# A change to a kernel

A Trainium2 kernel in raw Bass. Each change is traced through the code before it is run; then its result is given, and at the end why.

## The inputs

From the reference program:

~~~python
kernel_name = 'mk_conv_preact_d1_conv_nchw96_1f175a'
_drawn_inputs = setup_inputs
def setup_inputs(seed: int = 0):
    np.random.seed(seed)
    _w = jnp.asarray
    def _rec_inputs():
        import jax
        import jax.numpy as jnp
        _gk = jax.random.key(seed)
        x = -0.0002221 + 1 * jax.random.normal(jax.random.fold_in(_gk, 1), (4, 96, 256, 256), jnp.float32)
        return x
    x = _rec_inputs()
    def _L0_conv_setup():
        import jax, jax.numpy as jnp
        import numpy as np
        from jax import lax
        DIM = 96
        HID = int(DIM * 2.0)
        C2 = HID * 2
        P = 8
        B, H, W = (4, 256, 256)
        def _dwconv(x, w):
            return lax.conv_general_dilated(x, w, window_strides=(1, 1), padding='SAME', feature_group_count=x.shape[1], dimension_numbers=('NCHW', 'OIHW', 'NCHW'))
        key = jax.random.key(seed)
        ks = jax.random.split(key, 7)
        x = jax.random.normal(ks[0], (B, DIM, H, W), dtype=jnp.float32)
        w_in = jax.random.normal(ks[1], (C2, DIM), dtype=jnp.float32) * (1.0 / np.sqrt(DIM))
        w_dw = jax.random.normal(ks[2], (C2, 1, 3, 3), dtype=jnp.float32) * (1.0 / 3.0)
        w_dw3 = jax.random.normal(ks[3], (HID, 1, 3, 3), dtype=jnp.float32) * (1.0 / 3.0)
        w_dw5 = jax.random.normal(ks[4], (HID, 1, 5, 5), dtype=jnp.float32) * (1.0 / 5.0)
        fft_filt = jnp.ones((C2, 1, 1, P, P // 2 + 1), dtype=jnp.float32)
        w_out = jax.random.normal(ks[5], (DIM, HID), dtype=jnp.float32) * (1.0 / np.sqrt(HID))
        return {'x': x, 'w_in': w_in, 'w_dw': w_dw, 'w_dw3': w_dw3, 'w_dw5': w_dw5, 'fft_filt': fft_filt, 'w_out': w_out}
    _L0_conv_all = _L0_conv_setup()
    _L0_conv_in = {k: v for k, v in _L0_conv_all.items() if k in ('w_in', 'w_dw', 'w_dw3', 'w_dw5', 'fft_filt', 'w_out', )}
    del _L0_conv_all
    return {
        "x": x,
        "L0_conv_w_in": _L0_conv_in["w_in"],
        "L0_conv_w_dw": _L0_conv_in["w_dw"],
        "L0_conv_w_dw3": _L0_conv_in["w_dw3"],
        "L0_conv_w_dw5": _L0_conv_in["w_dw5"],
        "L0_conv_fft_filt": _L0_conv_in["fft_filt"],
        "L0_conv_w_out": _L0_conv_in["w_out"],
    }
def setup_inputs(seed=0):
    import zlib
    import numpy as np
    out = dict(_drawn_inputs(seed))
    spreads = {'L0_conv_fft_filt': (1.0, 0.2)}
    factors = {}
    for name, (base, spread) in spreads.items():
        noise = np.random.default_rng([zlib.crc32(name.encode()), seed]).standard_normal(out[name].shape)
        drawn = base * np.exp(spread * noise) if base else spread * noise
        out[name] = jnp.asarray(drawn.astype(out[name].dtype))
    for name, factor in factors.items():
        out[name] = (out[name] * factor).astype(out[name].dtype)
    return out
~~~

## The kernel

This version passes the check below. Parts that the changes do not touch are left out, as marked.

~~~python
from contextlib import ExitStack
import concourse.bass as bass
from concourse import mybir
F32 = mybir.dt.float32
F32R = mybir.dt.float32r
ALU = mybir.AluOpType
AF = mybir.ActivationFunctionType
B, DIM, H, W = 4, 96, 256, 256
HID = 2 * DIM
C2 = 2 * HID
PIX = H * W
P8 = 8
BR = H // P8
MC = W // P8
TJ = W // 16
OFF = 3
ROWPIX = P8 * W
CT = C2 // 128
NIDX = 14
TROW = NIDX + 8
ZT = 16
TAB = ZT * 2 * P8 * TROW
WIN = (2 * P8 - 1) * TROW + NIDX
XTAB = ZT * 2 * P8 * 4
KTAB = 15 * 16
KWIN = 7 * 16 + 8
NE = 11
NCOL = NIDX + 4
TILES = B * BR * TJ
TILES2 = B * BR * MC
EPS = 1e-5
EDGE = [(0, 4), (0, 3), (2, 1), (2, 0)]
def wait(eng, sem, value):
    if not isinstance(value, int) or value > 0:
        eng.wait_ge(sem, value)
def over(eng, n, body):
    body(0)
    with eng.Fori(1, n) as i:
        body(i)
def dram(tensor, offset, dims):
    return bass.AP(tensor.tensor, offset, dims)
def stage_a(nc, io, keep, scratch):
    CH = 2048
    NCH = PIX // CH
    RING = 4
    with ExitStack() as ctx:
        sb = lambda name, shape: ctx.enter_context(nc.sbuf_tensor(name, shape, F32))
        sem = lambda name: ctx.enter_context(nc.semaphore(name))
        ps = ctx.enter_context(nc.psum_tensor("psA", [128, 8, 512], F32))
# ... lines 50 to 79 left out
        g_in = sem("g_in")
# ... lines 81 to 89 left out
        @block.sync
        def _(sp):
            for dst, src in ((keep["ident"][:], io["ident"]), (keep["xmask"][:], io["xmask"]),
                             (dft[:], io["dft"]), (group[:], io["group"]), (wout[:], io["w_out"]),
                             (win[:], io["w_in"].rearrange("(t p) c -> p t c", p=128)),
                             (filt[:], io["filt"].rearrange("(t p) a b u v -> p t (a b u v)", p=128)),
                             (w1[:], io["w_dw"].rearrange("(t p) a u v -> p t (a u v)", p=128))):
                sp.dma_start(dst, src).then_inc(params, 16)
            sp.wait_ge(w2_clear, 1)
            w3 = io["w_dw3"].rearrange("o a u v -> o (a u) v")
            w5 = io["w_dw5"].rearrange("o a u v -> o (a u v)")
            mid = w2[:].rearrange("p t (u v) -> p t u v", u=5)[:, :, 1:4, 1:4]
            sp.dma_start(mid[:, 0], w3[0:128]).then_inc(w2_in, 16)
            sp.dma_start(mid[0:64, 1], w3[128:192]).then_inc(w2_in, 16)
            sp.dma_start(w2[64:128, 1], w5[0:64]).then_inc(w2_in, 16)
            sp.dma_start(w2[:, 2], w5[64:192]).then_inc(w2_in, 16)
            def load(img, q):
                for k in range(RING):
                    n = img * (NCH) + q * RING + k
                    wait(sp, x_used, n - (RING - 1))
                    sp.dma_start(xs[:, k], dram(io["x"], img * (DIM * PIX) + (q * RING + k) * CH, [[PIX, DIM], [1, CH]])
                                 ).then_inc(x_in[k], 16)
            for img in range(B):
                over(sp, NCH // RING, lambda q, img=img: load(img, q))
        @block.vector
        def _(v):
            def chain(ins):
                chain.n += 1
                ins.then_inc(vchain, 1)
                v.wait_ge(vchain, chain.n)
            chain.n = 0
            v.memset(w2[:], 0.0).then_inc(w2_clear, 1)
            def chunk_stats(img, q):
                for k in range(RING):
                    v.wait_ge(x_in[k], (img * (NCH // RING) + q + 1) * 16)
                    for j in range(CH // 512):
                        at = (q * RING + k) * (CH // 512) + j
                        ins = v.bn_stats(stats[:, at, :] if isinstance(at, int) else stats[:, bass.ds(at, 1), :],
                                         xs[:, k, j * 512:(j + 1) * 512])
                    ins.then_inc(x_used, 1)
            for img in range(B):
                if img:
                    v.wait_ge(aggr, img)
                over(v, NCH // RING, lambda q, img=img: chunk_stats(img, q))
                v.wait_ge(x_used, NCH * (img + 1))
                v.bn_aggr(mv[:, img, :], stats[:].rearrange("p a b -> p (a b)")).then_inc(aggr, 1)
            mg, dev, dv2, vin, ve, sd, r, t1, t2, t3 = (small[:, k, :] for k in range(10))
            v.wait_ge(g_mean, 1)
            chain(v.tensor_copy(mg, ps[0:DIM, 5, 0:B]))
            chain(v.tensor_tensor(dev, mv[:, :, 0], mg, ALU.subtract))
            chain(v.tensor_tensor(dv2, dev, dev, ALU.mult))
            v.tensor_tensor(vin, dv2, mv[:, :, 1], ALU.add).then_inc(g_in, 1)
            v.wait_ge(g_var, 1)
            v.tensor_scalar(ve, ps[0:DIM, 6, 0:B], EPS, None, ALU.add).then_inc(var_eps, 1)
            v.wait_ge(root, 1)
            chain(v.reciprocal(r, sd))
            v.wait_ge(var_eps, 1)
            chain(v.tensor_tensor(t1, r, r, ALU.mult))
            chain(v.tensor_tensor(t2, t1, ve, ALU.mult))
            chain(v.tensor_scalar(t3, t2, -0.5, 1.5, ALU.mult, ALU.add))
            chain(v.tensor_tensor(keep["scale"][:], r, t3, ALU.mult))
            chain(v.tensor_tensor(dev, mg, keep["scale"][:], ALU.mult))
            v.tensor_scalar(keep["shift"][:], dev, -1.0, None, ALU.mult)
        @block.tensor
        def _(pe):
            pe.wait_ge(params, 16 * 8)
            ident = keep["ident"]
            for t in range(CT):
                pe.transpose(ps[0:DIM, 0, t * 128:(t + 1) * 128], win[:, t, :], ident[:])
            for t in range(CT):
                pe.transpose(ps[0:40, 1, t * 128:(t + 1) * 128], filt[:, t, :], ident[:])
            for t in range(2):
                ins = pe.transpose(ps[0:DIM, 2, t * DIM:(t + 1) * DIM], wout[:, t * DIM:(t + 1) * DIM], ident[0:DIM, 0:DIM])
            ins.then_inc(turned, 1)
            pe.wait_ge(turned_sb, 1)
            for t in range(CT):
                ins = pe.matmul(ps[:, 3 + t // 2, (t % 2) * KTAB:(t % 2 + 1) * KTAB], filtT[:, t * 128:(t + 1) * 128], dft[:],
                                start=True, stop=True)
            ins.then_inc(kper_ps, 1)
            pe.wait_ge(aggr, B)
            pe.matmul(ps[0:DIM, 5, 0:B], group[:], mv[:, :, 0], start=True, stop=True).then_inc(g_mean, 1)
            pe.wait_ge(g_in, 1)
            pe.matmul(ps[0:DIM, 6, 0:B], group[:], small[:, 3, :], start=True, stop=True).then_inc(g_var, 1)
        @block.scalar
        def _(act):
            act.wait_ge(turned, 1)
            act.copy(filtT[:], ps[0:40, 1, 0:C2]).then_inc(turned_sb, 1)
            act.copy(keep["w_inT"][:], ps[0:DIM, 0, 0:C2])
            act.copy(keep["w_outT"][:].rearrange("p a b -> p (a b)"), ps[0:DIM, 2, 0:2 * DIM])
            act.wait_ge(kper_ps, 1)
            act.copy(kper[:, 0:2].rearrange("p a b -> p (a b)"), ps[:, 3, 0:2 * KTAB]).then_inc(kper_sb, 1)
            act.copy(kper[:, 2], ps[:, 4, 0:KTAB]).then_inc(kper_sb, 1)
            act.wait_ge(kper_sb, 2)
            act.dma_start(scratch["kper"].rearrange("(t p) k -> p t k", p=128), kper[:]).then_inc(kper_out, 16)
            act.wait_ge(tab_ready, 1)
            for t in range(CT):
                act.dma_start(scratch["tab"][t * 128:(t + 1) * 128], tab[:, t].rearrange("p a b c d -> p (a b c d)")).then_inc(tab_out, 16)
                act.dma_start(scratch["xtab"][t * 128:(t + 1) * 128], xtab[:, t].rearrange("p a b c d -> p (a b c d)")).then_inc(tab_out, 16)
            act.wait_ge(var_eps, 1)
            act.activation(small[:, 5, :], small[:, 4, :], AF.Sqrt).then_inc(root, 1)
            act.wait_ge(kper_out, 16)
            act.wait_ge(tab_out, 32 * CT)
        @block.gpsimd
        def _(pool):
            def chain(ins):
                chain.n += 1
                ins.then_inc(pchain, 1)
                pool.wait_ge(pchain, chain.n)
            chain.n = 0
            pool.memset(tab[:], 0.0)
            pool.memset(xtab[:], 0.0)
            chain(pool.memset(h[:], 0.0))
            pool.wait_ge(params, 16 * 8)
            pool.wait_ge(w2_in, 64)
            w1v = w1[:].rearrange("p t (a b) -> p t a b", a=3)
            w2v = w2[:].rearrange("p t (a b) -> p t a b", a=5)
            def rows_outer(ac, bc):
                chain(pool.tensor_tensor(prod[:], w1v[:, :, :, ac:ac + 1].broadcast_to([128, CT, 3, 5]),
                                         w2v[:, :, :, bc].unsqueeze(2).broadcast_to([128, CT, 3, 5]), ALU.mult))
            for ac in range(3):
                for bc in range(5):
                    rows_outer(ac, bc)
                    e = 6 - ac - bc
                    chain(pool.tensor_tensor(h[:, e], h[:, e], prod[:], ALU.add))
            for k, (ac, bc) in enumerate(EDGE):
                rows_outer(ac, bc)
                chain(pool.tensor_copy(h[:, 7 + k], prod[:]))
            chain(pool.memset(cf[:], 0.0))
            for a in range(3):
                for t in range(CT):
                    dst = cf[:, t, a:a + 5, :]
                    ins = pool.tensor_tensor(dst, dst, h[:, :, t, a, :].rearrange("p e b -> p b e"), ALU.add)
                chain(ins) if a == 2 else chain(ins)
            for z in range(ZT):
                zt = 7 - z if z < 8 else 23 - z
                for p in range(P8):
                    d = z - p
                    if not 0 <= d <= 6:
                        continue
                    for r in range(2):
                        if r == 1 and (z < 8) != (p + OFF < 8):
                            continue
                        pool.tensor_copy(tab[:, :, zt, r, p, 7:14], cf[:, :, d, 0:7])
                        ins = pool.tensor_copy(xtab[:, :, zt, r, p, :], cf[:, :, d, 7:NE])
            chain(ins)
            for z, p, a, b in ((7, 3, 0, 4), (7, 4, 0, 3), (8, 5, 2, 1), (8, 6, 2, 0)):
                zt = 7 - z if z < 8 else 23 - z
                for dst, e0, e1 in ((tab[:, :, zt, 1, p, 7:14], 0, 7), (xtab[:, :, zt, 1, p, :], 7, NE)):
                    ins = pool.tensor_tensor(dst, dst, h[:, e0:e1, :, a, b].rearrange("p e t -> p t e"), ALU.subtract)
            ins.then_inc(tab_ready, 1)
def stage_b(nc, io, keep, scratch):
    G = 4
    NG = BR // G
    NS = CT * G * 2
    by = lambda n: n % 3 == 2
    before = lambda n: sum(by(k) == by(n) for k in range(n))
    with ExitStack() as ctx:
        sb = lambda name, shape: ctx.enter_context(nc.sbuf_tensor(name, shape, F32))
        sem = lambda name: ctx.enter_context(nc.semaphore(name))
        ps = ctx.enter_context(nc.psum_tensor("psB", [128, 4, 1024], F32))
# ... lines 250 to 261 left out
        CHS = B * PIX
        block = ctx.enter_context(nc.Block())
        def groups(eng, group):
            for img in range(B):
                over(eng, NG // 2, lambda i, img=img: [group(img, 2 * i + par, NG * img + 2 * i + par, par) for par in range(2)])
        @block.sync
        def _(sp):
            def load(img, q, g, par):
                for k in range(G):
                    wait(sp, normed, G * g + k - (G - 1))
                    sp.dma_start(xs[:, k], dram(io["x"], img * (DIM * PIX) + (q * G + k) * ROWPIX, [[PIX, DIM], [1, ROWPIX]])
                                 ).then_inc(x_in[k], 16)
            groups(sp, load)
        @block.gpsimd
        def _(pool):
            def norm(img, q, g, par):
                for k in range(G):
                    pool.wait_ge(x_in[k], g * 16 + 16)
                    if k == 0:
                        wait(pool, mm, NS * (g - 1))
                    pool.tensor_tensor(xn[:, par, k], xs[:, k], keep["scale"][:, img:img + 1].broadcast_to([DIM, ROWPIX]), ALU.mult
                                       ).then_inc(scaled, 1)
                    pool.wait_ge(scaled, G * g + k + 1)
                    pool.tensor_tensor(xn[:, par, k], xn[:, par, k], keep["shift"][:, img:img + 1].broadcast_to([DIM, ROWPIX]), ALU.add
                                       ).then_inc(normed, 1)
            groups(pool, norm)
        @block.tensor
        def _(pe):
            def group(img, q, g, par):
                for n in range(NS):
                    t, k, half = n // (2 * G), n // 2 % G, n % 2
                    if t == 0 and half == 0:
                        pe.wait_ge(normed, G * g + k + 1)
                    old, og = (n - 4, g) if n >= 4 else (n + NS - 4, g - 1)
                    if not (isinstance(og, int) and og < 0):
                        pe.wait_ge(copied[by(old)], each_group[by(old)] * og + before(old) + 1)
                    for c in range(2):
                        at = half * 1024 + c * 512
                        ins = pe.matmul(ps[:, n % 4, c * 512:(c + 1) * 512], keep["w_inT"][:, t * 128:(t + 1) * 128],
                                        xn[:, par, k, at:at + 512], start=True, stop=True)
                    ins.then_inc(mm, 1)
            groups(pe, group)
        def copy_out(eng, copy, me, img, q, g, par, ts):
            for n in range(NS):
                t, k, half = n // (2 * G), n // 2 % G, n % 2
                if by(n) != me or t not in ts:
                    continue
                if before(n) == 0 or n - 3 < t * 2 * G:
                    wait(eng, stored[t], 16 * nparts[t] * g)
                eng.wait_ge(mm, NS * g + n + 1)
                copy(y[:, t, 32 * half:32 * half + 32, k].rearrange("p (r c) m -> p r c m", r=4),
                     ps[:, n % 4].rearrange("p (r m c) -> p r c m", r=4, c=8)).then_inc(copied[me], 1)
        @block.vector
        def _(v):
            groups(v, lambda *a: copy_out(v, v.tensor_copy, False, *a, range(CT)))
        @block.scalar
        def _(act):
            def group(img, q, g, par):
                for t in range(CT):
                    copy_out(act, act.copy, True, img, q, g, par, (t,))
                    for e in (False, True):
                        last = max(n for n in range(2 * G * (t + 1)) if by(n) == e)
                        act.wait_ge(copied[e], each_group[e] * g + before(last) + 1)
                    for pt, p0, p1, half, c0 in parts:
                        if pt == t:
                            act.dma_start(dram(scratch["y"][half], c0 * CHS + img * (BR * MC) + q * (G * MC),
                                               [[CHS, p1 - p0], [TILES2, P8 * P8], [1, G * MC]]),
                                          y[p0:p1, t].rearrange("p a b c -> p a (b c)")).then_inc(stored[t], 16)
            groups(act, group)
            for t in range(CT):
                act.wait_ge(stored[t], 16 * nparts[t] * B * NG)
def stage_c(nc, keep, scratch):
    NB = 5
    NR = 2 * P8
    WIDE = (0, 1, 3)
    EDGED = (0, 2, 4)
    PASSES = ((0, 0), (1, 0), (0, 1))
    QUART = TILES2 // 4
    with ExitStack() as ctx:
        sb = lambda name, shape, dt=F32: ctx.enter_context(nc.sbuf_tensor(name, shape, dt))
        sem = lambda name: ctx.enter_context(nc.semaphore(name))
        ps = ctx.enter_context(nc.psum_tensor("psC", [128, 8, 512], F32))
        PB, PM = 0, 1
        d = sb("d", [128, 2, B, BR, MC])
        yt = [sb(f"yt{k}", [128, 2, TILES2], F32R) for k in range(2)]
        ywrap = sb("ywrap", [128, 2, B * MC + 2])
        yedge = sb("yedge", [128, 2, 3, B * BR])
        win = sb("win_c", [128, 2, NR, TROW])
        xwin = sb("xwin", [128, 2, NR, 4])
        fwin = sb("fwin", [128, 2, KWIN])
        filt = sb("filt_c", [128, 2, 128])
        edge = sb("edge", [128, 2, NR, 4])
        cols = sb("cols", [128, 2, NR, NCOL])
        cols2 = sb("cols2", [128, 2, 2, P8, NIDX], F32R)
        mat = sb("mat", [128, 2, 2, 5, P8, 16])
        mat2 = sb("mat2", [128, 2, 2, 3, P8, 16], F32R)
        g1 = sb("g1", [128, 4, 512])
        g1w = sb("g1w", [128, 64])
        gt = sb("gt", [128, B, BR, TJ])
        zero = sb("zero", [128, 1])
        held = sb("held", [128, 2])
        d_in = [sem(f"d_in{s}") for s in range(2)]
        win_in = [sem(f"win_in{s}") for s in range(2)]
        clear = sem("clear")
        high_set = sem("high_set")
        low_set = sem("low_set")
        wrap_set = sem("wrap_set")
        yedge_set = sem("yedge_set")
        edge_set = sem("edge_set")
        filt_set = sem("filt_set")
        built = sem("built")
        cols_set = sem("cols_set")
        cols_high = sem("cols_high")
        cols_low = sem("cols_low")
        mat_set = sem("mat_set")
        prod = sem("prod_c")
        relu_set = sem("relu_set")
        gelu_set = sem("gelu_set")
        gated = sem("gated")
        g_out = sem("g_out")
        CHS = B * PIX
        CLEARS = 7
        block = ctx.enter_context(nc.Block())
        def tasks(eng, prepare, run):
            def pair(t, last=False):
                run(t, 0, t, 1)
                run(t, 1, None if last else t + 1, 0)
            for k in range(4):
                prepare(0, 0, k)
            pair(0)
            with eng.Fori(1, HID - 1) as t:
                pair(t)
            pair(HID - 1, True)
        @block.sync
        def _(sp):
            sp.wait_ge(clear, CLEARS)
            def load(t, s):
                u = 2 * t + s
                ys = scratch["y"][s]
                wait(sp, low_set, 4 * (u - 1))
                sp.dma_start(d[0:64, s].rearrange("p i b m -> p (i b m)"), dram(ys, t * CHS, [[TILES2, 64], [1, TILES2]])).then_inc(d_in[s], 16)
                sp.dma_start(d[64:128, s, :, 0:BR - 1].rearrange("p i b m -> p i (b m)"),
                             dram(ys, t * CHS + MC, [[TILES2, 64], [BR * MC, B], [1, (BR - 1) * MC]])).then_inc(d_in[s], 16)
                wait(sp, built, u - 1)
                c = t + s * HID
                sp.dma_start(win[:, s].rearrange("p a b -> p (a b)")[:, 0:WIN],
                             dram(scratch["tab"], c * TAB, [[NR * TROW, ZT], [1, 8], [1, WIN]])).then_inc(win_in[s], 16)
                sp.dma_start(xwin[:, s].rearrange("p a b -> p (a b)"),
                             dram(scratch["xtab"], c * XTAB, [[64, ZT], [0, 8], [1, 64]])).then_inc(win_in[s], 16)
                for r in range(2):
                    sp.dma_start(fwin[64 * r:64 * r + 64, s],
                                 dram(scratch["kper"], c * KTAB, [[16, 8], [1, 8], [1, KWIN]])).then_inc(win_in[s], 16)
            load(0, 0)
            load(0, 1)
            with sp.Fori(1, HID) as t:
                load(t, 0)
                load(t, 1)
        @block.tensor
        def _(pe):
            def build(t, s):
                u = 2 * t + s
                pe.wait_ge(filt_set, 2 * (u + 1))
                pe.wait_ge(edge_set, 2 * (u + 1))
                wait(pe, cols_set, u)
                out = ps[:, PB, 0:NR * NCOL].rearrange("p (a b) -> p a b", b=NCOL)
                pe.matmul(out[:, :, 0:NIDX], filt[:, s], win[:, s, :, 0:NIDX], start=True, stop=True)
                pe.matmul(out[:, :, NIDX:NCOL], filt[:, s], edge[:, s], start=True, stop=True).then_inc(built, 1)
            def wide(out, s, src):
                for n in range(9):
                    q, (pm, py) = n // 3, PASSES[n % 3]
                    ins = pe.matmul(out, mat2[:, s, pm, q].rearrange("p a b -> p (a b)"), src(yt[py][:, s], q), start=(n == 0), stop=(n == 8))
                return ins
            def narrow(out, s, row, kinds, src):
                for q in range(3):
                    ins = pe.matmul(out, mat[:, s, row, kinds[q]].rearrange("p a b -> p (a b)"), src(q), start=(q == 0), stop=(q == 2))
                return ins
            def multiply(t, s, k):
                u = 2 * t + s
                if k == 0:
                    pe.wait_ge(low_set, 4 * (u + 1))
                    pe.wait_ge(wrap_set, 2 * (u + 1))
                    pe.wait_ge(yedge_set, 2 * (u + 1))
                    pe.wait_ge(mat_set, u + 1)
                if s == 0:
                    wait(pe, gated, NB * t - 4 + k)
                else:
                    pe.wait_ge(relu_set, NB * t + k + 1)
                if k < 3:
                    ins = wide(ps[:, PM + k].rearrange("p (n j) -> p n j", j=4), s, lambda y, q:
                               y.rearrange("p (n m) -> p n m", m=MC)[:, :, 8 * k + q:8 * k + q + 7:2])
                elif k == 3:
                    wide(ps[:, PM + 3, 0:384].rearrange("p (j n) -> p j n", j=3), s, lambda y, q:
                         y.rearrange("p (n m) -> p m n", m=MC)[:, 24 + q:24 + q + 5:2])
                    ins = narrow(ps[:, PM + 3, 384:512], s, 0, EDGED, lambda q: yedge[:, s, q])
                else:
                    out = ps[:, PM + 4, 0:64].rearrange("p (i j) -> p i j", i=B)
                    narrow(out, s, 1, WIDE, lambda q: ywrap[:, s, q:q + B * MC].rearrange("p (i m) -> p i m", i=B)[:, :, 0:MC:2])
                    ins = narrow(out[:, :, 15], s, 1, EDGED, lambda q: ywrap[:, s, (30 + q) % MC:B * MC:MC])
                ins.then_inc(prod, 1)
            def run(t, s, tn, sn):
                for k in range(NB):
                    multiply(t, s, k)
                    if k == 0 and tn is not None:
                        build(tn, sn)
            pe.wait_ge(clear, CLEARS)
            tasks(pe, lambda t, s, k: build(t, s) if k == 0 else None, run)
        bank = lambda k: (ps[:, PM + k].rearrange("p (n j) -> p n j", j=4) if k < 3 else
                          ps[:, PM + k].rearrange("p (j n) -> p n j", j=4))
        @block.scalar
        def _(act):
            def inputs(t, s):
                act.wait_ge(win_in[s], 64 * (t + 1))
                for r in range(2):
                    half = slice(64 * r, 64 * r + 64)
                    w = fwin[half, s]
                    src = bass.AP(w.tensor, w.offset, [list(w.ap[0]), [16, 8], [1, 8]])
                    act.copy(filt[half, s, half].rearrange("p (a b) -> p a b", a=8), src).then_inc(filt_set, 1)
            def prepare(t, s, k):
                u = 2 * t + s
                if k == 0:
                    act.wait_ge(d_in[s], 32 * (t + 1))
                act.copy(yt[0][:, s, k * QUART:(k + 1) * QUART], d[:, s, k].rearrange("p b m -> p (b m)")).then_inc(high_set, 1)
                if k == 0:
                    act.wait_ge(built, u + 1)
                    act.copy(cols[:, s], ps[:, PB, 0:NR * NCOL].rearrange("p (a b) -> p a b", b=NCOL)).then_inc(cols_set, 1)
                if k == 1:
                    act.wait_ge(cols_set, u + 1)
                    act.copy(cols2[:, s, 0], cols[:, s, 0:P8, 0:NIDX]).then_inc(cols_high, 1)
                if k == 2:
                    for r, row in ((0, BR - 1), (1, 0)):
                        act.copy(ywrap[64 * r:64 * r + 64, s, 0:B * MC].rearrange("p (i m) -> p i m", i=B), d[0:64, s, :, row]
                                 ).then_inc(wrap_set, 1)
            def run(t, s, tn, sn):
                u = 2 * t + s
                if tn is not None:
                    inputs(tn, sn)
                for k in range(NB):
                    part = g1[:, k] if k < 4 else g1w[:]
                    if s == 0:
                        act.wait_ge(prod, NB * u + k + 1)
                        wait(act, gated, NB * t - 4 + k)
                        if k < 4:
                            act.activation(part.rearrange("p (n j) -> p n j", j=4), bank(k), AF.Relu).then_inc(relu_set, 1)
                        else:
                            act.activation(part, ps[:, PM + 4, 0:64], AF.Relu).then_inc(relu_set, 1)
                    if k < 4 and tn is not None:
                        prepare(tn, sn, k)
                    if s == 0:
                        act.wait_ge(relu_set, NB * t + k + 1)
                        act.activation(part, part, AF.Gelu).then_inc(gelu_set, 1)
            act.wait_ge(clear, CLEARS)
            inputs(0, 0)
            tasks(act, prepare, run)
        @block.vector
        def _(v):
            v.memset(filt[:], 0.0).then_inc(clear, 1)
            v.memset(win[:], 0.0).then_inc(clear, 1)
            v.memset(zero[:], 0.0).then_inc(clear, 1)
            v.memset(d[64:128, :, :, BR - 1], 0.0).then_inc(clear, 1)
            v.memset(ywrap[:], 0.0).then_inc(clear, 1)
            v.memset(mat[:], 0.0).then_inc(clear, 1)
            v.memset(mat2[:].bitcast(F32), 0.0).then_inc(clear, 1)
            v.wait_ge(clear, CLEARS)
            def inputs(t, s):
                v.wait_ge(win_in[s], 64 * (t + 1))
                for q, at in ((0, 9), (1, 3)):
                    v.scalar_tensor_tensor(edge[:, s, :, 2 * q:2 * q + 2], xwin[:, s, :, 2 * q:2 * q + 2], keep["xmask"][:, q:q + 1],
                                           win[:, s, :, at:at + 2], ALU.mult, ALU.add).then_inc(edge_set, 1)
            def prepare(t, s, k):
                u = 2 * t + s
                part = slice(k * QUART, (k + 1) * QUART)
                v.wait_ge(high_set, 4 * u + k + 1)
                v.tensor_tensor(yt[1][:, s, part], d[:, s, k].rearrange("p b m -> p (b m)"), yt[0][:, s, part].bitcast(F32), ALU.subtract
                                ).then_inc(low_set, 1)
                if k == 1:
                    v.wait_ge(cols_high, u + 1)
                    v.tensor_tensor(cols2[:, s, 1], cols[:, s, 0:P8, 0:NIDX], cols2[:, s, 0].bitcast(F32), ALU.subtract
                                    ).then_inc(cols_low, 1)
                if k == 2:
                    col = lambda m, n: d[:, s].rearrange("p i b m -> p m (i b)")[:, m:m + n]
                    v.tensor_copy(yedge[:, s, 0:2], col(MC - 2, 2)).then_inc(yedge_set, 1)
                    v.tensor_copy(yedge[:, s, 2:3], col(0, 1)).then_inc(yedge_set, 1)
            def run(t, s, tn, sn):
                u = 2 * t + s
                if tn is not None:
                    inputs(tn, sn)
                for k in range(NB):
                    if s == 1:
                        v.wait_ge(prod, NB * u + k + 1)
                        v.wait_ge(gelu_set, NB * t + k + 1)
                        if k == 0:
                            wait(v, g_out, 16 * t)
                        if k < 4:
                            v.scalar_tensor_tensor(gt[:, :, :, 4 * k:4 * k + 4].rearrange("p i b j -> p (i b) j"), bank(k), 0.0,
                                                   g1[:, k].rearrange("p (n j) -> p n j", j=4), ALU.max, ALU.mult).then_inc(gated, 1)
                        else:
                            v.wait_ge(gated, NB * t + 4)
                            rows = lambda a: a.rearrange("p (i j) -> p i j", i=B)
                            v.scalar_tensor_tensor(gt[:, :, BR - 1], rows(ps[:, PM + 4, 0:64]), 0.0, rows(g1w[:]),
                                                   ALU.max, ALU.mult).then_inc(gated, 1)
                    if k < 4 and tn is not None:
                        prepare(tn, sn, k)
            inputs(0, 0)
            tasks(v, prepare, run)
        @block.gpsimd
        def _(pool):
            def spread(t, s):
                pool.wait_ge(cols_low, 2 * t + s + 1)
                pool.tensor_tensor(held[:, s:s + 1], zero[:], zero[:], ALU.add)
                for kind, c0, c1, at in ((0, 0, 8, 6), (2, 2, 11, 0), (2, 11, 13, NIDX), (4, 13, 15, NIDX + 2), (4, 15, 16, 5)):
                    src = cols[:, s, :, at:at + c1 - c0].rearrange("p (r a) b -> p r a b", r=2)
                    pool.tensor_copy(mat[:, s, :, kind, :, c0:c1], src)
                for kind, q, c0, c1, at in ((1, 1, 2, 16, 0), (3, 2, 10, 16, 0)):
                    pool.tensor_copy(mat[:, s, 1, kind, :, c0:c1], cols[:, s, P8:, at:at + c1 - c0])
                for q, c0, c1, at in ((0, 0, 8, 6), (1, 2, 16, 0), (2, 10, 16, 0)):
                    ins = pool.tensor_copy(mat2[:, s, :, q, :, c0:c1], cols2[:, s, :, :, at:at + c1 - c0])
                ins.then_inc(mat_set, 1)
            def run(t, s, tn, sn):
                if tn is not None:
                    spread(tn, sn)
                if s == 1:
                    pool.wait_ge(gated, NB * (t + 1))
                    pool.dma_start(dram(scratch["g"], t * (128 * TILES), [[TILES, 128], [1, TILES]]),
                                   gt[:].rearrange("p a b c -> p (a b c)")).then_inc(g_out, 16)
            pool.wait_ge(clear, CLEARS)
            tasks(pool, lambda t, s, k: spread(t, s) if k == 0 else None, run)
            pool.wait_ge(g_out, 16 * HID)
def stage_d(nc, io, keep, scratch):
    NP = 16 * 512
    with ExitStack() as ctx:
        sb = lambda name, shape: ctx.enter_context(nc.sbuf_tensor(name, shape, F32))
        sem = lambda name: ctx.enter_context(nc.semaphore(name))
        ps = ctx.enter_context(nc.psum_tensor("psD", [128, 8, 512], F32))
        g = sb("g", [DIM, 2, 2, NP])
        xt = sb("xt", [DIM, 2, BR, W])
        g_in = [sem(f"gd_in{k}") for k in range(2)]
        x_in = [sem(f"xd_in{k}") for k in range(2)]
        mm = sem("mm_d")
        added = sem("added")
        out_st = [sem(f"out_st{k}") for k in range(2)]
        block = ctx.enter_context(nc.Block())
        moves = lambda p: 16 if p < 5 else 32
        before = lambda p: sum(moves(q) for q in range(p % 2, p, 2))
        total = [before(8 + k) for k in range(2)]
        def rows(ap, img, p, slot):
            top = OFF + p
            full = BR if top < 8 else BR - 1
            yield dram(ap, img * (DIM * PIX) + top * W, [[PIX, DIM], [ROWPIX, full], [1, W]]), xt[:, slot, 0:full]
            if full < BR:
                yield dram(ap, img * (DIM * PIX) + (top - 8) * W, [[PIX, DIM], [1, W]]), xt[:, slot, BR - 1]
        def each(eng, strip):
            over(eng, B, lambda img: [strip(img, p, 8 * img + p, p % 2) for p in range(P8)])
        @block.sync
        def _(sp):
            def load(img, p, n, slot):
                wait(sp, mm, 16 * (n - 1))
                for kt in range(2):
                    sp.dma_start(g[:, slot, kt].rearrange("p (a b) -> p a b", b=512),
                                 dram(scratch["g"], kt * DIM * 128 * TILES + p * 16 * TILES + img * 512,
                                      [[128 * TILES, DIM], [TILES, 16], [1, 512]])).then_inc(g_in[slot], 16)
                wait(sp, out_st[slot], img * total[slot] + before(p))
                for far, near in rows(io["x"], img, p, slot):
                    sp.dma_start(near, far).then_inc(x_in[slot], 16)
            each(sp, load)
        @block.tensor
        def _(pe):
            def strip(img, p, n, slot):
                pe.wait_ge(g_in[slot], 32 * 4 * img + 32 * (p // 2 + 1))
                for c in range(16):
                    wait(pe, added, 16 * n + c - 7)
                    for kt in range(2):
                        ins = pe.matmul(ps[0:DIM, c % 8, :], keep["w_outT"][:, kt], g[:, slot, kt, c * 512:(c + 1) * 512],
                                        start=(kt == 0), stop=(kt == 1))
                    ins.then_inc(mm, 1)
            each(pe, strip)
        @block.vector
        def _(v):
            def strip(img, p, n, slot):
                v.wait_ge(x_in[slot], img * total[slot] + before(p) + moves(p))
                for c in range(16):
                    v.wait_ge(mm, 16 * n + c + 1)
                    nj = TJ if c < 13 else TJ - 1
                    add = ps[0:DIM, c % 8].rearrange("p (b j) -> p b j", j=TJ)
                    if nj < TJ:
                        dst = xt[:, slot, :, c - 13]
                        v.tensor_tensor(dst, add[:, :, nj], dst, ALU.add)
                    dst = xt[:, slot, :, OFF + c:OFF + c + 16 * (nj - 1) + 1:16]
                    v.tensor_tensor(dst, add[:, :, 0:nj], dst, ALU.add).then_inc(added, 1)
            each(v, strip)
        @block.scalar
        def _(act):
            def store(img, p, n, slot):
                act.wait_ge(added, 16 * (n + 1))
                for far, near in rows(io["out"], img, p, slot):
                    act.dma_start(far, near).then_inc(out_st[slot], 16)
            each(act, store)
            for k in range(2):
                act.wait_ge(out_st[k], B * total[k])
def build(nc, io):
    with ExitStack() as ctx:
        sb = lambda name, shape: ctx.enter_context(nc.sbuf_tensor(name, shape, F32))
        keep = {
            "ident": sb("ident", [128, 128]),
            "xmask": sb("xmask", [128, 2]),
            "w_inT": sb("w_inT", [DIM, C2]),
            "w_outT": sb("w_outT", [DIM, 2, DIM]),
            "scale": sb("scale", [DIM, B]),
            "shift": sb("shift", [DIM, B]),
        }
        scratch = {
            "kper": nc.dram_tensor("kper_d", [C2, KTAB], F32).ap(),
            "tab": nc.dram_tensor("tab_d", [C2, TAB], F32).ap(),
            "xtab": nc.dram_tensor("xtab_d", [C2, XTAB], F32).ap(),
            "y": [nc.dram_tensor(f"y{s}_d", [HID, B * PIX], F32).ap() for s in range(2)],
            "g": nc.dram_tensor("g_d", [HID, 128 * TILES], F32).ap(),
        }
        stage_a(nc, io, keep, scratch)
        stage_b(nc, io, keep, scratch)
        stage_c(nc, keep, scratch)
        stage_d(nc, io, keep, scratch)
def constants():
    import numpy as np
    ident = np.eye(128, dtype=np.float32)
    group = np.zeros((DIM, DIM), np.float32)
# ... lines 686 to 694 left out
_INS = {"x": "x", "w_in": "L0_conv_w_in", "w_dw": "L0_conv_w_dw", "w_dw3": "L0_conv_w_dw3", "w_dw5": "L0_conv_w_dw5",
        "filt": "L0_conv_fft_filt", "w_out": "L0_conv_w_out"}
def kernel(**inputs):
    import numpy as _np
    import concourse.bacc as _bacc
    from concourse import mybir as _mybir
    from concourse.bass_utils import run_bass_kernel_spmd as _run
    nc = _bacc.Bacc("TRN2", target_bir_lowering=False, num_devices=1)
    arrays, io = {}, {}
    for name, full in _INS.items():
        arrays[f"in_{name}"] = _np.ascontiguousarray(inputs[full])
    for name, value in constants().items():
        arrays[f"in_{name}"] = value
    for name, a in arrays.items():
        io[name[3:]] = nc.dram_tensor(name, a.shape, _mybir.dt.from_np(a.dtype), kind="ExternalInput").ap()
    io["out"] = nc.dram_tensor("out_0", (B, DIM, H, W), _mybir.dt.float32, kind="ExternalOutput").ap()
    build(nc, io)
    r = _run(nc, [arrays], core_ids=[0])
    return r.results[0]["out_0"]
~~~

## The check

Each version is built for the chip and then run in the instruction-level simulator with its race detector on. The run must end, and the outputs must be finite and agree with the reference within bounds. A version can fail by a data race, a semaphore race, a deadlock, NaN or inf, wrong values, a read of memory that it has not written, or a refusal by the build. The simulator fills memory that was never written with NaN and refuses most reads of bytes that still belong to an earlier tile.

## Change 1, to the kernel above

~~~diff
--- before.py
+++ after.py
@@ -375,7 +375,6 @@
         cols_low = sem("cols_low")
         mat_set = sem("mat_set")
         prod = sem("prod_c")
-        relu_set = sem("relu_set")
         gelu_set = sem("gelu_set")
         gated = sem("gated")
         g_out = sem("g_out")
@@ -384,10 +383,9 @@
         block = ctx.enter_context(nc.Block())
         def tasks(eng, prepare, run):
             def pair(t, last=False):
-                run(t, 0, t, 1)
-                run(t, 1, None if last else t + 1, 0)
-            for k in range(4):
-                prepare(0, 0, k)
+                run(t, 0, (t, 1), None if last else (t + 1, 0))
+                run(t, 1, None if last else (t + 1, 0), None if last else (t + 1, 1))
+            prepare(0, 0)
             pair(0)
             with eng.Fori(1, HID - 1) as t:
                 pair(t)
@@ -398,10 +396,6 @@
             def load(t, s):
                 u = 2 * t + s
                 ys = scratch["y"][s]
-                wait(sp, low_set, 4 * (u - 1))
-                sp.dma_start(d[0:64, s].rearrange("p i b m -> p (i b m)"), dram(ys, t * CHS, [[TILES2, 64], [1, TILES2]])).then_inc(d_in[s], 16)
-                sp.dma_start(d[64:128, s, :, 0:BR - 1].rearrange("p i b m -> p i (b m)"),
-                             dram(ys, t * CHS + MC, [[TILES2, 64], [BR * MC, B], [1, (BR - 1) * MC]])).then_inc(d_in[s], 16)
                 wait(sp, built, u - 1)
                 c = t + s * HID
                 sp.dma_start(win[:, s].rearrange("p a b -> p (a b)")[:, 0:WIN],
@@ -411,11 +405,24 @@
                 for r in range(2):
                     sp.dma_start(fwin[64 * r:64 * r + 64, s],
                                  dram(scratch["kper"], c * KTAB, [[16, 8], [1, 8], [1, KWIN]])).then_inc(win_in[s], 16)
-            load(0, 0)
-            load(0, 1)
-            with sp.Fori(1, HID) as t:
+                wait(sp, low_set, 4 * (u - 1))
+                sp.dma_start(d[0:64, s].rearrange("p i b m -> p (i b m)"), dram(ys, t * CHS, [[TILES2, 64], [1, TILES2]])).then_inc(d_in[s], 16)
+                sp.dma_start(d[64:128, s, :, 0:BR - 1].rearrange("p i b m -> p i (b m)"),
+                             dram(ys, t * CHS + MC, [[TILES2, 64], [BR * MC, B], [1, (BR - 1) * MC]])).then_inc(d_in[s], 16)
+            def store(t):
+                sp.wait_ge(gated, NB * (t + 1))
+                sp.dma_start(dram(scratch["g"], t * (128 * TILES), [[TILES, 128], [1, TILES]]),
+                             gt[:].rearrange("p a b c -> p (a b c)")).then_inc(g_out, 16)
+            for t in range(2):
                 load(t, 0)
                 load(t, 1)
+            with sp.Fori(2, HID) as t:
+                load(t, 0)
+                store(t - 2)
+                load(t, 1)
+            store(HID - 2)
+            store(HID - 1)
+            sp.wait_ge(g_out, 16 * HID)
         @block.tensor
         def _(pe):
             def build(t, s):
@@ -445,7 +452,7 @@
                 if s == 0:
                     wait(pe, gated, NB * t - 4 + k)
                 else:
-                    pe.wait_ge(relu_set, NB * t + k + 1)
+                    pe.wait_ge(gelu_set, NB * t + k + 1)
                 if k < 3:
                     ins = wide(ps[:, PM + k].rearrange("p (n j) -> p n j", j=4), s, lambda y, q:
                                y.rearrange("p (n m) -> p n m", m=MC)[:, :, 8 * k + q:8 * k + q + 7:2])
@@ -458,13 +465,13 @@
                     narrow(out, s, 1, WIDE, lambda q: ywrap[:, s, q:q + B * MC].rearrange("p (i m) -> p i m", i=B)[:, :, 0:MC:2])
                     ins = narrow(out[:, :, 15], s, 1, EDGED, lambda q: ywrap[:, s, (30 + q) % MC:B * MC:MC])
                 ins.then_inc(prod, 1)
-            def run(t, s, tn, sn):
+            def run(t, s, following, after):
+                if following:
+                    build(*following)
                 for k in range(NB):
                     multiply(t, s, k)
-                    if k == 0 and tn is not None:
-                        build(tn, sn)
             pe.wait_ge(clear, CLEARS)
-            tasks(pe, lambda t, s, k: build(t, s) if k == 0 else None, run)
+            tasks(pe, build, run)
         bank = lambda k: (ps[:, PM + k].rearrange("p (n j) -> p n j", j=4) if k < 3 else
                           ps[:, PM + k].rearrange("p (j n) -> p n j", j=4))
         @block.scalar
@@ -476,41 +483,43 @@
                     w = fwin[half, s]
                     src = bass.AP(w.tensor, w.offset, [list(w.ap[0]), [16, 8], [1, 8]])
                     act.copy(filt[half, s, half].rearrange("p (a b) -> p a b", a=8), src).then_inc(filt_set, 1)
-            def prepare(t, s, k):
+            def columns(t, s):
                 u = 2 * t + s
+                act.wait_ge(built, u + 1)
+                act.copy(cols[:, s], ps[:, PB, 0:NR * NCOL].rearrange("p (a b) -> p a b", b=NCOL)).then_inc(cols_set, 1)
+                act.wait_ge(cols_set, u + 1)
+                act.copy(cols2[:, s, 0], cols[:, s, 0:P8, 0:NIDX]).then_inc(cols_high, 1)
+            def split(t, s, k):
                 if k == 0:
                     act.wait_ge(d_in[s], 32 * (t + 1))
                 act.copy(yt[0][:, s, k * QUART:(k + 1) * QUART], d[:, s, k].rearrange("p b m -> p (b m)")).then_inc(high_set, 1)
-                if k == 0:
-                    act.wait_ge(built, u + 1)
-                    act.copy(cols[:, s], ps[:, PB, 0:NR * NCOL].rearrange("p (a b) -> p a b", b=NCOL)).then_inc(cols_set, 1)
-                if k == 1:
-                    act.wait_ge(cols_set, u + 1)
-                    act.copy(cols2[:, s, 0], cols[:, s, 0:P8, 0:NIDX]).then_inc(cols_high, 1)
                 if k == 2:
                     for r, row in ((0, BR - 1), (1, 0)):
                         act.copy(ywrap[64 * r:64 * r + 64, s, 0:B * MC].rearrange("p (i m) -> p i m", i=B), d[0:64, s, :, row]
                                  ).then_inc(wrap_set, 1)
-            def run(t, s, tn, sn):
+            def prepare(t, s):
+                columns(t, s)
+                for k in range(4):
+                    split(t, s, k)
+            def run(t, s, following, after):
                 u = 2 * t + s
-                if tn is not None:
-                    inputs(tn, sn)
+                if following:
+                    columns(*following)
                 for k in range(NB):
-                    part = g1[:, k] if k < 4 else g1w[:]
+                    if following and k < 4:
+                        split(*following, k)
+                    if after and k == 3:
+                        inputs(*after)
                     if s == 0:
                         act.wait_ge(prod, NB * u + k + 1)
                         wait(act, gated, NB * t - 4 + k)
                         if k < 4:
-                            act.activation(part.rearrange("p (n j) -> p n j", j=4), bank(k), AF.Relu).then_inc(relu_set, 1)
+                            act.activation(g1[:, k].rearrange("p (n j) -> p n j", j=4), bank(k), AF.Gelu).then_inc(gelu_set, 1)
                         else:
-                            act.activation(part, ps[:, PM + 4, 0:64], AF.Relu).then_inc(relu_set, 1)
-                    if k < 4 and tn is not None:
-                        prepare(tn, sn, k)
-                    if s == 0:
-                        act.wait_ge(relu_set, NB * t + k + 1)
-                        act.activation(part, part, AF.Gelu).then_inc(gelu_set, 1)
+                            act.activation(g1w[:], ps[:, PM + 4, 0:64], AF.Gelu).then_inc(gelu_set, 1)
             act.wait_ge(clear, CLEARS)
             inputs(0, 0)
+            inputs(0, 1)
             tasks(act, prepare, run)
         @block.vector
         def _(v):
@@ -527,25 +536,34 @@
                 for q, at in ((0, 9), (1, 3)):
                     v.scalar_tensor_tensor(edge[:, s, :, 2 * q:2 * q + 2], xwin[:, s, :, 2 * q:2 * q + 2], keep["xmask"][:, q:q + 1],
                                            win[:, s, :, at:at + 2], ALU.mult, ALU.add).then_inc(edge_set, 1)
-            def prepare(t, s, k):
+            def columns(t, s):
+                u = 2 * t + s
+                v.wait_ge(cols_high, u + 1)
+                v.tensor_tensor(cols2[:, s, 1], cols[:, s, 0:P8, 0:NIDX], cols2[:, s, 0].bitcast(F32), ALU.subtract
+                                ).then_inc(cols_low, 1)
+            def split(t, s, k):
                 u = 2 * t + s
                 part = slice(k * QUART, (k + 1) * QUART)
                 v.wait_ge(high_set, 4 * u + k + 1)
                 v.tensor_tensor(yt[1][:, s, part], d[:, s, k].rearrange("p b m -> p (b m)"), yt[0][:, s, part].bitcast(F32), ALU.subtract
                                 ).then_inc(low_set, 1)
-                if k == 1:
-                    v.wait_ge(cols_high, u + 1)
-                    v.tensor_tensor(cols2[:, s, 1], cols[:, s, 0:P8, 0:NIDX], cols2[:, s, 0].bitcast(F32), ALU.subtract
-                                    ).then_inc(cols_low, 1)
                 if k == 2:
                     col = lambda m, n: d[:, s].rearrange("p i b m -> p m (i b)")[:, m:m + n]
                     v.tensor_copy(yedge[:, s, 0:2], col(MC - 2, 2)).then_inc(yedge_set, 1)
                     v.tensor_copy(yedge[:, s, 2:3], col(0, 1)).then_inc(yedge_set, 1)
-            def run(t, s, tn, sn):
+            def prepare(t, s):
+                columns(t, s)
+                for k in range(4):
+                    split(t, s, k)
+            def run(t, s, following, after):
                 u = 2 * t + s
-                if tn is not None:
-                    inputs(tn, sn)
+                if following:
+                    columns(*following)
                 for k in range(NB):
+                    if following and k < 4:
+                        split(*following, k)
+                    if after and k == 3:
+                        inputs(*after)
                     if s == 1:
                         v.wait_ge(prod, NB * u + k + 1)
                         v.wait_ge(gelu_set, NB * t + k + 1)
@@ -559,9 +577,8 @@
                             rows = lambda a: a.rearrange("p (i j) -> p i j", i=B)
                             v.scalar_tensor_tensor(gt[:, :, BR - 1], rows(ps[:, PM + 4, 0:64]), 0.0, rows(g1w[:]),
                                                    ALU.max, ALU.mult).then_inc(gated, 1)
-                    if k < 4 and tn is not None:
-                        prepare(tn, sn, k)
             inputs(0, 0)
+            inputs(0, 1)
             tasks(v, prepare, run)
         @block.gpsimd
         def _(pool):
@@ -576,16 +593,11 @@
                 for q, c0, c1, at in ((0, 0, 8, 6), (1, 2, 16, 0), (2, 10, 16, 0)):
                     ins = pool.tensor_copy(mat2[:, s, :, q, :, c0:c1], cols2[:, s, :, :, at:at + c1 - c0])
                 ins.then_inc(mat_set, 1)
-            def run(t, s, tn, sn):
-                if tn is not None:
-                    spread(tn, sn)
-                if s == 1:
-                    pool.wait_ge(gated, NB * (t + 1))
-                    pool.dma_start(dram(scratch["g"], t * (128 * TILES), [[TILES, 128], [1, TILES]]),
-                                   gt[:].rearrange("p a b c -> p (a b c)")).then_inc(g_out, 16)
+            def run(t, s, following, after):
+                if following:
+                    spread(*following)
             pool.wait_ge(clear, CLEARS)
-            tasks(pool, lambda t, s, k: spread(t, s) if k == 0 else None, run)
-            pool.wait_ge(g_out, 16 * HID)
+            tasks(pool, spread, run)
 def stage_d(nc, io, keep, scratch):
     NP = 16 * 512
     with ExitStack() as ctx:
@@ -596,6 +608,7 @@
         xt = sb("xt", [DIM, 2, BR, W])
         g_in = [sem(f"gd_in{k}") for k in range(2)]
         x_in = [sem(f"xd_in{k}") for k in range(2)]
+        rectified = sem("rectified")
         mm = sem("mm_d")
         added = sem("added")
         out_st = [sem(f"out_st{k}") for k in range(2)]
@@ -626,8 +639,9 @@
         @block.tensor
         def _(pe):
             def strip(img, p, n, slot):
-                pe.wait_ge(g_in[slot], 32 * 4 * img + 32 * (p // 2 + 1))
                 for c in range(16):
+                    if c % 4 == 0:
+                        pe.wait_ge(rectified, 4 * n + c // 4 + 1)
                     wait(pe, added, 16 * n + c - 7)
                     for kt in range(2):
                         ins = pe.matmul(ps[0:DIM, c % 8, :], keep["w_outT"][:, kt], g[:, slot, kt, c * 512:(c + 1) * 512],
@@ -650,11 +664,25 @@
             each(v, strip)
         @block.scalar
         def _(act):
-            def store(img, p, n, slot):
-                act.wait_ge(added, 16 * (n + 1))
-                for far, near in rows(io["out"], img, p, slot):
-                    act.dma_start(far, near).then_inc(out_st[slot], 16)
-            each(act, store)
+            def rectify(img, p):
+                slot = p % 2
+                act.wait_ge(g_in[slot], 32 * 4 * img + 32 * (p // 2 + 1))
+                for q in range(4):
+                    part = g[:, slot, :, q * (NP // 4):(q + 1) * (NP // 4)]
+                    act.activation(part, part, AF.Relu).then_inc(rectified, 1)
+            def image(img, last):
+                for p in range(P8):
+                    if p < P8 - 1:
+                        rectify(img, p + 1)
+                    elif not last:
+                        rectify(img + 1, 0)
+                    act.wait_ge(added, 16 * (8 * img + p + 1))
+                    for far, near in rows(io["out"], img, p, p % 2):
+                        act.dma_start(far, near).then_inc(out_st[p % 2], 16)
+            rectify(0, 0)
+            with act.Fori(0, B - 1) as img:
+                image(img, False)
+            image(B - 1, True)
             for k in range(2):
                 act.wait_ge(out_st[k], B * total[k])
 def build(nc, io):
~~~

### Trace

1. The diff, in order.
- `relu_set` is removed.
- `tasks` now passes `following` (task u+1) and `after` (task u+2), with a single `prepare(0, 0)`.
- SP `load` issues `win`, `xwin` and `fwin` first, then `d`. SP also takes over the `gt` store, with `g_out`.
- PE waits on `gelu_set` for s=1, and `build` moves ahead of all multiplies.
- ACT is split into `columns`/`split`. `inputs` runs at k=3 for u+2, and one Gelu goes from PSUM straight to `g1`/`g1w`.
- VectorE gets the same split.
- Pool loses the store.
- Stage d adds `rectified` and an in-place Relu on `g`. PE waits on `rectified`, and ACT runs `rectify` one strip ahead of the stores.

2. Names and coverage. Both users of `relu_set` (the PE wait, the ACT increments and wait) are gone. Startup covers `inputs` for u=0 and 1. Run u then covers u+2: (0,0) gives (1,0), and (0,1) gives (1,1). In the last pair `run(191, 0, (191, 1), None)` still builds u=383, whose inputs came from run 381. Each task gets exactly one inputs, one build, one columns, four splits and one spread, so the counts 2(u+1), u+1 and 4(u+1) hold.

3. Does the value survive? Before: max(y,0)·gelu(relu(x)). Now `gt` holds max(y,0)·gelu(x), and stage d applies Relu. Gelu is negative only for negative x, and max(y,0) is not negative, so relu(max(y,0)·gelu(x)) = max(y,0)·relu(gelu(x)), the old value. The Relu comes before the `w_outT` matmul, the only reader of `g`. The values agree.

4. Banks 1 to 5 and `g1`. PE s=0 step k waits `gated` ≥ 5t−4+k. For t=1, k=0 that is 1, the first gate of task 0. Gelu waits `prod` ≥ 5u+k+1 and the same `gated` value, so VectorE is finished with `g1[:, k]`. PE s=1 overwrites the bank only after `gelu_set` ≥ 5t+k+1, which the PSUM-reading Gelu itself posts. VectorE waits `prod` and `gelu_set`. No bank has two users at once.

5. Bank 0. Build(u+1) waits `cols_set` ≥ u+1, posted by columns(u)'s copy out of the bank. The first build skips its zero wait. Closed.

6. Build now precedes multiply(u,0), so its `mat_set` wait no longer stands ahead of it. Who protects `cols[:, s]`, rewritten by columns(u+1)? The old contents are those of u−1, read by spread(u−1) and by VectorE. `built` = u+2 comes from PE after every multiply(u−1), whose k=0 waited `mat_set` ≥ u, meaning spread(u−1) is done; that spread waited `cols_low` ≥ u. At u=2, columns(3) waits `built` ≥ 4, behind multiply(1) with `mat_set` ≥ 2, so spread(1) has finished. `cols2` has the same guard.

7. `mat`, `mat2`, `yt`, `ywrap`, `yedge` of slot u−1 are read by multiply(u−1). The Trainium skill's TensorE page states that matmuls start and complete in program order, so build(u+1)'s increment implies that those reads are over. ACT waits it in `columns(*following)` before any `split`. VectorE follows through `cols_high` and `high_set`, Pool through `cols_low`. Closed for all five.

8. `filt` and `edge` are rewritten for u+2 during run u. Could build(u) still be reading them? Both writers wait `win_in[s]` ≥ 64(t+1), and that load waited `built` ≥ u+1 (the load's u−1 with u+2 put in). Build(u) is therefore complete. The same value protects `win`, and since build(u) waited `filt_set` and `edge_set` at 2(u+1), also `fwin` and `xwin`. Both waiters had passed before the next increments, so no wait on `win_in` is ambiguous.

9. `d[:, s]` for u+2 waits `low_set` ≥ 4(u+1). Low part 3 of task u follows the `yedge` copies on VectorE, and waits high part 3, which follows ACT's `ywrap` copies. These engines are strict FIFO and each later semaphore rides on a later instruction. `d_in` is waited by ACT alone, before those parts.

10. SP order against a cycle. First trips: load(0,0), load(0,1) need nothing. load(1,0) needs `built` 1, `low_set` 4, met by startup. load(1,1) needs 2 and 8, met in run 0. load(2,0) needs 3 and 12, met in run 1. store(0) needs `gated` 5, met in run 1. load(2,1) needs 4 and 16, met in run 2. Can run 1 finish without load(2,0)? It uses the inputs of u=3, loaded by load(1,1), and `d` of u=2. Yes. Run 2 needs inputs of u=4 from load(2,0), which depended on run 1 only. Run 3 needs inputs of u=5 (load(2,1), which depended on run 2) and `g_out` ≥ 16 from store(0), already issued.
Middle, t: run(t,1) needs store(t−1). Ahead of that store stands load(t+1,0), which wants `built` 2t+1 and `low_set` 4(2t+1), both from run 2t−1. No cycle. End: load(191,1) wants `built` 382 and `low_set` 4·382, from run 380's build and splits of u=381; then store(190), store(191) run after their gates.

11. Engine order inside a run. Run 2t: ACT interleaves split k with Gelu k. Gelu k needs PE multiply k, which needs `low_set` of u (previous run) and gates of task t−1 (VectorE's previous run). VectorE in run 2t needs only ACT's splits and `win_in`. Run 2t+1: ACT waits for no gate. PE's build needs `filt_set` and `edge_set` from run 2t k=3, reached without it. Closed.

12. `gt` and `g_out`. The store waits all five gates. The next write waits `g_out` ≥ 16t at k=0, so one store is in flight and the full sixteen means it has landed. SP is a legal issuer for a same-dtype copy. SP's last `wait_ge(g_out, 16 * HID)` closes the stage before stage d reads DRAM.

13. Stage d, `g`. `part` is [96, 2, 2048], SBUF to SBUF on ACT, legal. Quarter q covers matmul chunks 4q to 4q+3, since 4·512 = 2048, both kt. PE waits `rectified` ≥ 4n+q+1: strip 0 wants 1 to 4, strip 31 wants 125 to 128, and 32·4 = 128 are posted. `g_in` waits for slot 0 are 32, 64, 96, 128, then image 1 starts at 160, matching 128·img+32·(p//2+1). Load n waits `mm` ≥ 16(n−1), hence strip n−2 is rectified and read before its slot is refilled. That also places the earlier ACT wait before the new `g_in` increments.

14. Stage d deadlock? ACT at strip n does rectify(n+1) before store n. Load n+1's `g` needs strips up to n−1 multiplied, and SP first passes load n's `x` part, needing stores through n−2. All are earlier on ACT. At n=1: rectify(2) needs `mm` ≥ 16 from strip 0, and load 1's `x` needs no store. `Fori(0, B - 1)` covers images 0 to 2 and rectifies image 3's strip 0; the final call omits a further one. All ACT wait values are positive at img=0.

15. Constants and stage_b are partly left out, but neither changed. SBUF allocation is unchanged, and one semaphore moves from stage c to stage d.

16. No fault was followed to a failure. The riskiest new access is ACT's early overwrite of `cols` and `yt` after the earlier build. It is closed by `act.wait_ge(built, u + 1)` in `columns`, standing behind multiply(u−2) and its `mat_set` wait. The forecast is a pass; the remaining risk is an unforeseen numeric or builder detail.

Verdict before the run: it passes the check (chance of passing: 91 in 100).

### Result

The version passed the check.

## Why change 1 passed

A near version failed with a data race:

~~~text
RaceCondition: Single-core race (core 0)
READ(filt_c) without proper synchronization with prior op WRITE(filt_c) which is Activation instruction #400, but this READ is only synchronized with Activation instructions through #399.
Prior Instruction I-6592 : ACT TensorCopy wait:S[win_in0]>=64 out=[dt.float32@filt_c_set:[[256, 64], [1, 64]]] in=[dt.float32@fwin_set:[[240, 64], [16, 8], [1, 8]]]  update:S[filt_set]++1
[cut]
~~~

From that version to this one:

~~~diff
--- before.py
+++ after.py
@@ -499,5 +499,4 @@
                                  ).then_inc(wrap_set, 1)
             def prepare(t, s):
-                inputs(t, s)
                 columns(t, s)
                 for k in range(4):
@@ -520,4 +519,5 @@
                             act.activation(g1w[:], ps[:, PM + 4, 0:64], AF.Gelu).then_inc(gelu_set, 1)
             act.wait_ge(clear, CLEARS)
+            inputs(0, 0)
             inputs(0, 1)
             tasks(act, prepare, run)
@@ -553,5 +553,4 @@
                     v.tensor_copy(yedge[:, s, 2:3], col(0, 1)).then_inc(yedge_set, 1)
             def prepare(t, s):
-                inputs(t, s)
                 columns(t, s)
                 for k in range(4):
@@ -579,4 +578,5 @@
                             v.scalar_tensor_tensor(gt[:, :, BR - 1], rows(ps[:, PM + 4, 0:64]), 0.0, rows(g1w[:]),
                                                    ALU.max, ALU.mult).then_inc(gated, 1)
+            inputs(0, 0)
             inputs(0, 1)
             tasks(v, prepare, run)
~~~

The startup order of `inputs` is the easiest place to break. `filt_set` and `edge_set` each serve both slots, and PE's `build(t, s)` only counts: `pe.wait_ge(filt_set, 2 * (u + 1))`. The count names task u only if the `inputs` calls run in task order. This version keeps that with `inputs(0, 0)` ahead of `inputs(0, 1)`. Later calls follow at k=3 for u+2.

In the near version `inputs(0, 1)` stood before `tasks`, and `inputs(0, 0)` ran inside `prepare(0, 0)`. Slot 1's two copies raised `filt_set` to 2, so `build(0, 0)` could read `filt[:, 0]` before slot 0's copies. The message fits: the unordered write is ACT #400, a copy from `fwin` to `filt_c` that waits `S[win_in0]>=64`, so it belongs to slot 0. The read is covered only through #399, likely slot 1's second copy. The reader is likely `build(0, 0)`'s matmul, as the printed text does not name it.

VectorE's calls had the same inversion on `edge_set`; no message printed shows that race. The deciding rule comes from the code and the message: where a wait takes only part of the equal increments of a shared counting semaphore, the count identifies a producer only through the order of its increments.

On a chip. No chip run of this version is shown, and a pass in the simulator leaves that open.

The trace in hindsight. Steps 6 to 8 decided the pass by tying each slot's reuse to `built` and `mat_set`, and their counts recompute correctly.

Step 11 is false in "VectorE in run 2t needs only ACT's splits and `win_in`": `columns` also waits `cols_high`, posted by ACT's `columns`. No cycle follows, since ACT's `columns` needs only PE's build.

The gap is in step 2. It counts "Startup covers `inputs` for u=0 and 1" but never tests their order against the shared `filt_set`, which is where the near version broke. The pass settles the doubt about an unforeseen numeric or builder detail for the simulator check only. Step 15 sets the left-out constants and stage_b aside without guessing.

To carry over. When startup calls are hoisted out of a prepare function and two slots share one counting semaphore, check that the calls still run in the task order the waits count, as well as that their number is right.
